# A change to a kernel

A Trainium2 kernel in Tile. Each change is traced through the code before it is run; then its result is given, and at the end why.

## The inputs

From the reference program:

~~~python
kernel_name = 'mk_gnn_preln_d1_gnn_r8_0cdbfd'
_drawn_inputs = setup_inputs
def setup_inputs(seed: int=0):
    np.random.seed(seed)
    _w = jnp.asarray
    def _rec_inputs():
        import jax
        import jax.numpy as jnp
        _gk = jax.random.key(seed)
        x = -0.0008691 + 1 * jax.random.normal(jax.random.fold_in(_gk, 1), (6250, 128), jnp.float32)
        _s = jax.random.randint(jax.random.fold_in(_gk, 2), (100000,), 0, 6250, jnp.int32)
        _d = jax.random.randint(jax.random.fold_in(_gk, 3), (100000,), 0, 6250, jnp.int32)
        _loop = jnp.arange(6250, dtype=jnp.int32)
        src = jnp.concatenate([_s, _d, _loop])
        dst = jnp.concatenate([_d, _s, _loop])
        _o = jnp.argsort(dst, stable=True)
        src = src[_o]
        dst = dst[_o]
        return (x, src, dst)
    x, src, dst = _rec_inputs()
    def _L0_gnn_setup():
        import jax, jax.numpy as jnp
        import numpy as np
        N_NODES = 1250
        N_EDGES = 80000
        IN_CH = 128
        OUT_CH = 128
        key = jax.random.key(seed)
        k1, k2, k3, k4 = jax.random.split(key, 4)
        x = jax.random.normal(k1, (N_NODES, IN_CH), dtype=jnp.float32)
        edge_index = jax.random.randint(k2, (2, N_EDGES), 0, N_NODES, dtype=jnp.int64)
        bound = 1.0 / np.sqrt(2 * IN_CH)
        W = jax.random.uniform(k3, (OUT_CH, 2 * IN_CH), dtype=jnp.float32, minval=-bound, maxval=bound)
        b = jax.random.uniform(k4, (OUT_CH,), dtype=jnp.float32, minval=-bound, maxval=bound)
        return {'x': x, 'W': W, 'b': b, 'edge_index': edge_index}
    _L0_gnn_all = _L0_gnn_setup()
    _L0_gnn_in = {k: v for k, v in _L0_gnn_all.items() if k in ('W', 'b')}
    del _L0_gnn_all
    return {'x': x, 'src': src, 'dst': dst, 'L0_gnn_W': _L0_gnn_in['W'], 'L0_gnn_b': _L0_gnn_in['b']}
def setup_inputs(seed=0):
    import zlib
    import numpy as np
    out = dict(_drawn_inputs(seed))
    spreads = {}
    factors = {}
    for name, (base, spread) in spreads.items():
        noise = np.random.default_rng([zlib.crc32(name.encode()), seed]).standard_normal(out[name].shape)
        drawn = base * np.exp(spread * noise) if base else spread * noise
        out[name] = jnp.asarray(drawn.astype(out[name].dtype))
    for name, factor in factors.items():
        out[name] = (out[name] * factor).astype(out[name].dtype)
    return out
~~~

## The kernel

This version passes the check below. Parts that the changes do not touch are left out, as marked.

~~~python
import math
from contextlib import ExitStack
import concourse.bass as bass
import concourse.tile as tile
from concourse import mybir
from concourse.masks import make_identity
F32 = mybir.dt.float32
BF16 = mybir.dt.bfloat16
I32 = mybir.dt.int32
U32 = mybir.dt.uint32
I16 = mybir.dt.int16
F16 = mybir.dt.float16
F32R = mybir.dt.float32r
AF = mybir.ActivationFunctionType
ALU = mybir.AluOpType
PSUM = bass.MemoryType.PSUM
DRAM = bass.MemoryType.DRAM
P = 128
FMAX = float.fromhex("0x1.fffffep+127")
BMAX = float.fromhex("0x1p+125")
BIG = 1.0e38
EPS = 1e-5
MAGIC = 12582912.0
L = 125
LD = 49
WIN = 1792
REST = 512
LEAST = 256
KL = 440
HEAD = 64
SH = 43
U = 8
GB = 6
LEAD = 16
TL = 10
NEAR = 4
SQ = 25
def divisor_near(n, target, most):
    return min((d for d in range(1, most + 1) if n % d == 0), key=lambda d: abs(d - target))
def gnn_kernel(tc, x, src, dst, W, b, out):
    nc = tc.nc
    N, C = x.shape
    E = src.shape[0]
    Q = N // L
    assert C == P and Q * L == N and Q <= 50 and P * LD >= N and E >= WIN
    SB = divisor_near(E, max(math.isqrt(E), 1 + E // 400), 2048)
    NB = E // SB
    assert NB <= 512
    W2 = WIN
    NBLK = W2 // P
    assert W2 % P == 0
    NS = KL
    NG = NS // U
    assert NS % U == 0
    lo = [b * P * N // E - NEAR for b in range(NBLK)]
    WD = max((b + 1) * P * N // E + NEAR - lo[b] + 1 for b in range(NBLK))
    own = [(max(0, lo[b]), min(LD, lo[b] + WD)) for b in range(NBLK)]
    assert WD % 2 == 1 and all(a < z for a, z in own) and own[0][0] == 0 and own[-1][1] == LD
    assert all(own[b + 1][0] <= own[b][1] for b in range(NBLK - 1)) and 0 < SQ < Q
    KF = 64 + Q
    LASTD = N - (P - 1) * LD
    SPLIT = ((0, L // 16 * 16), (L // 16 * 16, L))
    V = nc.vector
    G_ = nc.gpsimd
    A_ = nc.scalar
    T_ = nc.tensor
    def at(ap, offset, pattern):
        return bass.AP(tensor=ap.tensor, offset=ap.offset + offset, ap=pattern)
    def gather(o, table, idx):
        return G_.indirect_dma_start(out=o, out_offset=None, in_=table,
                                     in_offset=bass.IndirectOffsetOnAxis(ap=idx, axis=0))
    def follow(later, earlier):
        tc.add_manual_dep(later.ins, earlier.ins.name,
                          mybir.DependencyInfo(mybir.DependencyClass.Sync, mybir.DependencyReason.DATA),
                          reason="pace")
    with ExitStack() as ctx:
        const = ctx.enter_context(tc.tile_pool(name="const", bufs=1))
        dram = ctx.enter_context(tc.tile_pool(name="dram", bufs=1, space=DRAM))
        Bt = dram.tile([N, C], F32, name="Bt")
        At = dram.tile([N, C], F32, name="At")
        SelD = dram.tile([KF, Q, L + 1], F16, name="SelD")
        M = dram.tile([P * NS + 1, C], F32, name="M")
        M0 = dram.tile([P * HEAD, C], F32, name="M0")
        rest_list = dram.tile([P * (REST + 8)], I32, name="rest_list")
        M_v = M[:P * NS].rearrange("(p k) c -> p k c", k=NS)
        M0_v = M0.rearrange("(p k) c -> p k c", k=HEAD)
        bad = const.tile([1, 1], I32, name="bad")
        ident = const.tile([P, P], F32, name="ident")
        with ExitStack() as body:
            body.enter_context(tc.manual_schedule())
            keep = body.enter_context(tc.tile_pool(name="keep", bufs=1))
            rows = body.enter_context(tc.tile_pool(name="rows", bufs=GB))
            identb = keep.tile([P, P], BF16, name="identb")
            Bp = keep.tile([L + 1, 2, Q, C], F32R, name="Bp")
            Sel = keep.tile([KF, Q, L + 1], F16, name="Sel")
            TQ = keep.tile([P, NBLK, P], BF16, name="TQ")
            TD = keep.tile([P, NBLK, P], BF16, name="TD")
            TV = keep.tile([P, NBLK, P], BF16, name="TV")
            Vf = [keep.tile([KF, TL * LD], F16, name=f"Vf{i}") for i in range(2)]
            vbias = keep.tile([Q, 3], F32, name="vbias")
            sbias = keep.tile([P, Q], F32, name="sbias")
            dd = keep.tile([P, LD, 1], BF16, name="dd")
            lob = keep.tile([P, NBLK], F32, name="lob")
            far = keep.tile([P, 1], F32, name="far")
            qq = keep.tile([P, Q - SQ, TL], BF16, name="qq")
            jj = keep.tile([P, WD, TL], BF16, name="jj")
            Diff = keep.tile([P, 2, P], F32, name="Diff")
            vs = keep.tile([P, TL // 2 * LD], F32, name="vs")
            ridx = keep.tile([P, NS], I32, name="ridx")
            sdl = keep.tile([P, REST], F32, name="sdl")
            slim = keep.tile([P, NS], F32, name="slim")
            badc = keep.tile([P, 16], F32, name="badc")
            ones = keep.tile([P, P], F32, name="ones")
            ends = keep.tile([P, LD], F32, name="ends")
            last_e = keep.tile([P, LD], I32, name="last_e")
            has = keep.tile([P, LD], F32, name="has")
            rowbase = keep.tile([P, 1], F32, name="rowbase")
            head_i = keep.tile([P, 2], I32, name="head_i")
            head = keep.tile([P, C], F32, name="head")
            tail = keep.tile([P, C], F32, name="tail")
            R48 = keep.tile([P, LD % U, C], F32, name="R48")
# ... lines 122 to 124 left out
            def gather_row():
                k = state["gathered"]
                state["gathered"] = k + 1
                i, j = divmod(k, U)
                if j == 0:
                    Gt[i] = rows.tile([P, U, C], F32, name="G")
                g = gather(Gt[i][:, j], Bt[:, :], ridx[:, k:k + 1])
                if k > LEAD and k % 2 == 0:
                    follow(g, steps[k - LEAD])
            def stream_step():
# ... lines 135 to 139 left out
                G = Gt[i]
# ... lines 141 to 149 left out
            def extract(d):
                g, j = divmod(d, U)
                if j == 0:
                    Rt.append(rows.tile([P, U, C], F32, name="G") if g < LD // U else R48)
                return gather(Rt[g][:, j], M[:, :], last_e[:, d:d + 1])
# ... lines 155 to 158 left out
            def onehots(t):
                if t >= len(tiles):
                    return [], []
                l0, nl = tiles[t]
                h = hots[t % 2]
                if t < 2:
                    oneh[t] = (h.tile([P, NBLK, Q + 1, TL], BF16, name="OHQ"),
                               h.tile([P, NBLK, WD, TL], BF16, name="OHD"))
                    G_.memset(oneh[t][0][:, :, 0], 1.0)
                else:
                    oneh[t] = oneh[t - 2]
                oq, od = oneh[t]
                ls = slice(l0, l0 + nl)
                def each(ap, b0, b1, n):
                    return at(ap, b0 * P + l0, [list(ap.ap[0]), [P, b1 - b0], [0, n], [1, nl]])
                def every(ap, b0, b1, n):
                    return at(ap, 0, [list(ap.ap[0]), [0, b1 - b0], [TL, n], [1, nl]])
                def sgn(a):
                    A_.activation(oq[:, :, a, :nl], TQ[:, :, ls], AF.Sign, scale=2.0, bias=sbias[:, a:a + 1])
                def is_q(b0, b1):
                    V.tensor_tensor(oq[:, b0:b1, SQ + 1:, :nl], each(TQ, b0, b1, Q - SQ), every(qq, b0, b1, Q - SQ),
                                    ALU.is_equal)
                def is_d():
                    V.tensor_tensor(od[:, :, :, :nl], each(TD, 0, NBLK, WD), every(jj, 0, NBLK, WD), ALU.is_equal)
                def val_of():
                    V.tensor_tensor(od[:, :, :, :nl], od[:, :, :, :nl], each(TV, 0, NBLK, WD), ALU.mult)
                def val_last():
                    def all_(ap):
                        return ap.rearrange("p (o b) -> p o b", o=1).to_broadcast([P, LD, NBLK])
                    od_last = oneh["last"] = accp.tile([P, LD, NBLK], BF16, name="od_last")
                    tdl = accp.tile([P, NBLK], BF16, name="tdl")
                    V.tensor_tensor(tdl, TD[:, :, P - 1], lob, ALU.subtract)
                    V.tensor_tensor(od_last, all_(tdl), dd.to_broadcast([P, LD, NBLK]), ALU.is_equal)
                    V.tensor_tensor(od_last, od_last, all_(TV[:, :, P - 1]), ALU.mult)
                half = NBLK // 2
                return [lambda a=a: sgn(a) for a in range(1, SQ + 1)], \
                       [lambda: is_q(0, half), lambda: is_q(half, NBLK), is_d, val_of] + \
                       [val_last] * (t == len(tiles) - 1)
            def products(t, bank):
                if t >= len(tiles):
                    return []
                l0, nl = tiles[t]
                n = cols[t]
                m = n // 2
                st = {}
                f = Vf[t % 2]
                def mat(k, b_, odd):
                    if k == 0 and b_ == 0 and not odd:
                        st["v"] = bank()
                    oq, od = oneh[t]
                    l = 2 * k + odd
                    d0, d1 = own[b_]
                    o = st["v"][64 * odd:64 * odd + Q + 1, k * LD + d0:k * LD + d1]
                    r = at(od, (b_ * WD + d0 - lo[b_]) * TL + l, [list(od.ap[0]), [TL, d1 - d0]])
                    if l0 + l == P - 1:
                        o = st["v"][64 * odd:64 * odd + Q + 1, k * LD:(k + 1) * LD]
                        r = oneh["last"][:, :, b_]
                    T_.matmul(o, oq[:, b_, :, l], r, start=k == 0 and b_ == 0, stop=b_ == NBLK - 1,
                              skip_group_check=True)
                def out_():
                    for r in (0, 64):
                        A_.copy(vs[r:r + Q + 1, :m], st["v"][r:r + Q + 1, :m])
                def diff():
                    for j in range(2):
                        T_.matmul(st["v"][:, j * m:j * m + m], Diff[:, j], vs[:, :m], start=True, stop=True)
                def rows_u():
                    A_.activation(f[:Q, :n], st["v"][:Q, :n], AF.Identity, bias=vbias[:, 0:1])
                def rows_t():
                    A_.activation(st["v"][:Q, :n], st["v"][:Q, :n], AF.Square, bias=vbias[:, 1:2])
                    A_.activation(f[64:64 + Q, :n], st["v"][:Q, :n], AF.Identity, scale=0.5, bias=vbias[:, 2:3])
                return [lambda k=k, b_=b_, o=o: mat(k, b_, o) for k in range(nl // 2) for b_ in range(NBLK)
                        for o in (0, 1)], [out_, diff, rows_u, rows_t]
            with ExitStack() as pre:
                pool = pre.enter_context(tc.tile_pool(name="pre", bufs=1))
                cmp_ = ExitStack()
                hots.append(hotx.enter_context(tc.tile_pool(name="hot0", bufs=1, side="right", reuse_waits="tile")))
                work = cmp_.enter_context(tc.tile_pool(name="work", bufs=3, side="right"))
                qa = pool.tile([P, W2], F32, name="qa")
                kk = pool.tile([P, REST], F32, name="kk")
                q16 = pool.tile([P, W2], BF16, name="q16")
                heads = pool.tile([P, 1], F32, name="heads")
                part0 = pool.tile([P, 2], F32, name="part0")
                w_sb = pool.tile([P, 2 * C], F32, name="w_sb")
                b_sb = pool.tile([1, C], F32, name="b_sb")
                nmr = pool.tile([L, Q], F32, name="nmr")
                bs = pool.tile([1, 2 * P - 1], F32, name="bs")
                lasts_f = sdl[:1, :NB]
                dl = pool.tile([P, WIN], BF16, name="dl")
                ps_d = pre.enter_context(tc.tile_pool(name="ps_d", bufs=1, space=PSUM))
                ps_t = pre.enter_context(tc.tile_pool(name="ps_t", bufs=1, space=PSUM))
                ps_m = pre.enter_context(tc.tile_pool(name="ps_m", bufs=3, space=PSUM))
                dup = ps_d.tile([P, W2], F32, name="dup")
                lasts_i = pool.tile([1, NB], I32, name="lasts_i")
# ... lines 252 to 257 left out
                def load_x(g, engines):
                    n = min(U, Q - g * U)
                    if g not in xg:
                        xg[g] = rows.tile([P, U, C], F32, name="G") if n == U else pool.tile([P, n, C], F32, name="xt")
                    for e, (p0, p1) in zip(engines, SPLIT):
                        e.dma_start(xg[g][p0:p1, :n], x_q[p0:p1, g * U:g * U + n])
# ... lines 264 to 268 left out
                thr = pool.tile([P, 1], F32, name="thr")
                G_.iota(thr, pattern=[[1, 1]], base=0, channel_multiplier=LD, allow_small_or_imprecise_dtypes=True)
                nthr = pool.tile([P, 1], F32, name="nthr")
                G_.iota(nthr, pattern=[[1, 1]], base=1, channel_multiplier=-LD, allow_small_or_imprecise_dtypes=True)
                mid25 = pool.tile([P, 1], F32, name="mid25")
# ... lines 274 to 276 left out
                eps = pool.tile([L, 1], F32, name="eps")
# ... lines 278 to 280 left out
                negid = pool.tile([P, P], F32R, name="negid")
                V.tensor_scalar_mul(negid, ident, -1.0)
                onesb = pool.tile([3, P], BF16, name="onesb")
                V.memset(onesb, 1.0)
                rr = pool.tile([KF, L + 1], F32, name="rr")
                part = pool.tile([KF, 1], F32, name="part")
                on = pool.tile([KF, 2], F32, name="on")
                r64 = pool.tile([KF, L + 1], F32, name="r64")
                cm = pool.tile([KF, L + 1], F16, name="cm")
                G_.iota(rr, pattern=[[1, L + 1]], base=-63, channel_multiplier=0, allow_small_or_imprecise_dtypes=True)
                dg = pool.tile([Q, 2, L + 1], F16, name="dg")
# ... lines 292 to 295 left out
                none = pool.tile([1, 3, C], F32, name="none")
# ... lines 297 to 309 left out
                p = ps_m.tile([P, 512], F32, name="pm")
                T_.matmul(p[:, :NB], ones[:1, :], lasts_f, start=True, stop=True)
                below = pool.tile([P, 1], F32, name="below")
                below_i = pool.tile([P, 1], I32, name="below_i")
                within = pool.tile([P, 1], F32, name="within")
                begin = pool.tile([P, 1], F32, name="begin")
                begin_i = pool.tile([P, 1], I32, name="begin_i")
# ... lines 317 to 320 left out
                dwin = pool.tile([P, WIN], I32, name="dwin")
                swin = pool.tile([P, WIN], I32, name="swin")
                blk = swin[:, :SB]
                gather(blk, dst.rearrange("(b s) -> b s", s=SB), below_i[:, 0:1])
                mids = work.tile([P, W2], BF16, name="mids", bufs=1)
# ... lines 326 to 331 left out
                stats = pool.tile([L, Q, 6], F32, name="stats")
                mv = pool.tile([L, Q, 2], F32, name="mv")
                rstd = pool.tile([L, Q], F32, name="rstd")
                def moments(g):
                    for q in range(g * U, min(g * U + U, Q)):
                        V.bn_stats(stats[:, q], xg[g][:L, q % U])
                def averages(g):
                    for q in range(g * U, min(g * U + U, Q)):
                        V.bn_aggr(mv[:, q], stats[:, q])
                def group(g):
                    return slice(g * U, min(g * U + U, Q))
                def scales_a(g):
                    A_.activation(rstd[:, group(g)], mv[:, group(g), 1], AF.Sqrt, bias=eps)
                def scales_b(g):
                    r = rstd[:, group(g)]
                    V.reciprocal(r, r)
                    V.scalar_tensor_tensor(nmr[:, group(g)], mv[:, group(g), 0], -1.0, r, op0=ALU.mult, op1=ALU.mult)
                w12 = pool.tile([P, C], F32, name="w12")
                V.tensor_sub(w12, w_sb[:, :C], w_sb[:, C:])
                bb = pool.tile([1, 3, C], BF16, name="bb")
                bl = pool.tile([1, C], F32, name="bl")
                b3 = pool.tile([3, 2, C], BF16, name="b3")
# ... lines 354 to 360 left out
                for g in range(3, 7):
                    n = min(U, Q - g * U)
                    xg[g] = rows.tile([P, U, C], F32, name="G") if g < GB else pool.tile([P, n, C], F32, name="xt")
# ... lines 364 to 379 left out
                pb = ps_m.tile([P, 512], F32, name="pm")
                T_.matmul(pb[:1, :P], begin, ident, start=True, stop=True)
                wT = pool.tile([P, 2 * C], F32, name="wT")
                p = ps_m.tile([P, 512], F32, name="pm")
# ... lines 384 to 420 left out
                lower = pool.tile([P, P], F32, name="lower")
# ... lines 422 to 437 left out
                KA = work.tile([P, 64 + W2], I16, name="KA", bufs=1)
                KB = work.tile([P, 64 + W2], I16, name="KB", bufs=1)
                nres = pool.tile([P, 1], F32, name="nres")
                base_i = pool.tile([P, 2], I32, name="base_i")
                def count(e, s):
                    for c0 in range(0, W2, 512):
                        c1 = min(c0 + 512, W2)
                        T_.matmul(dup[:, c0:c1], identb, e[:, c0:c1], start=s == 1, stop=s == SH + 2)
                def shift(s):
                    e = work.tile([P, W2], BF16, name="eq")
                    i1 = KB[:, 65 - s:65 - s + W2] if s % 2 else KA[:, 64 - s:64 - s + W2]
                    V.tensor_tensor(e, KA[:, 64:], i1, ALU.is_equal)
                    count(e, s)
                def deep():
                    s = SH + 1
                    e = work.tile([P, W2], BF16, name="eq")
                    V.memset(e[:, :s], 0.0)
                    V.tensor_tensor(e[:, s:], dl[:, s:], dl[:, :W2 - s], ALU.is_equal)
                    count(e, s)
                def off():
                    e = work.tile([P, W2], BF16, name="eq")
                    V.tensor_scalar(e, mids, far, None, op0=ALU.is_gt)
                    count(e, SH + 2)
                def turned(s, t, b0):
                    g = min(4, NBLK - b0)
                    pt = ps_m.tile([P, 4, P], BF16, name="ptb", tag="pm")
                    for j in range(g):
                        T_.transpose(pt[:, j], s[:, (b0 + j) * P:(b0 + j + 1) * P], identb)
                    if t is TD:
                        for j in range(g):
                            A_.activation(t[:, b0 + j], pt[:, j], AF.Identity, scale=1.0 / 64, bias=lob[:, b0 + j:b0 + j + 1])
                    else:
                        A_.copy(t[:, b0:b0 + g], pt[:, :g])
# ... lines 471 to 474 left out
                def move(i):
                    spans = {9: ((0, REST), (1024, W2 - 512)), 10: ((0, REST),)}.get(i, ((0, W2 - (1 << i)),))
                    for a, z in spans:
                        a1, z1 = a + (1 << i), z + (1 << i)
                        V.tensor_scalar(sh_[:, a:z], pk[:, a1:z1], 1 << (19 + i), None, op0=ALU.bitwise_and)
                        V.copy_predicated(pk[:, a:z], sh_[:, a:z], pk[:, a1:z1])
                def bases():
                    V.tensor_scalar(nres, csum[:, W2 - 1:W2], -1.0, float(W2), op0=ALU.mult, op1=ALU.add)
                    pn = ps_m.tile([P, 512], F32, name="pm")
# ... lines 484 to 493 left out
                def scatter(n):
                    G_.indirect_dma_start(out=rest_list.rearrange("(e o) -> e o", o=1),
                                          out_offset=bass.IndirectOffsetOnAxis(ap=base_i[:, n:n + 1], axis=0),
                                          in_=words[:, n * LEAST:(n + 1) * LEAST], in_offset=None)
                def spread():
                    for n in (1, 0):
                        c = slice(n * LEAST, (n + 1) * LEAST)
                        V.tensor_scalar(words[:, c], pk[:, c], 13, 63, op0=ALU.logical_shift_right, op1=ALU.bitwise_and)
                        V.tensor_tensor(sdl[:, c], words[:, c], kk[:, c], ALU.max)
                        V.tensor_scalar(words[:, c], sdl[:, c], thr, None, op0=ALU.add)
                        V.tensor_scalar(words[:, c], words[:, c], 13, None, op0=ALU.logical_shift_left)
                        V.tensor_scalar(pk[:, c], pk[:, c], 8191, None, op0=ALU.bitwise_and)
                        V.tensor_tensor(words[:, c], words[:, c], pk[:, c], ALU.bitwise_or)
                        scatter(n)
                    nc.sync.dma_start(parts, at(rest_list, 0, [[NS, P], [1, NS + 1]]))
# ... lines 509 to 522 left out
                lw = ln.enter_context(tc.tile_pool(name="lw", bufs=2))
                st = {}
                pts = ps_t.tile([P, 2, 2, P], F32, name="pt")
                def norm(i, j):
                    q = 2 * i + j
                    if j == 0:
                        st["xn", i] = lw.tile([L, 2, C], F32, name="xn")
                        st["pt", i] = pts[:, i % 2]
                    A_.activation(st["xn", i][:, j], xg[q // U][:L, q % U], AF.Identity, scale=rstd[:, q:q + 1],
                                  bias=nmr[:, q:q + 1])
                def turn(i):
                    for j in range(2):
                        T_.transpose(st["pt", i][:, j, :L], st["xn", i][:, j], ident[:L, :L])
                def relu(i):
                    st["hT", i] = lw.tile([P, 2, P], F32, name="hT")
                    A_.activation(st["hT", i][:, :, :L], st["pt", i][:, :, :L], AF.Relu)
                def weigh(i, j):
                    if j == 0:
                        st["pm", i] = ps_m.tile([P, 2, 2 * C], F32, name="pm")
                    pm = st["pm", i]
                    T_.matmul(pm[:L, j], st["hT", i][:, j, :L], wT, start=j == 0, stop=False, skip_group_check=True)
                    if j == 1:
                        T_.matmul(pm[:L, :, C:], onesb[:, :L], b3, start=False, stop=False, skip_group_check=True)
                def keep_all(i):
                    if i % 2 == 0:
                        st["ba", i // 2] = lw.tile([L, 4, 2 * C], F32, name="ba", bufs=2)
                    A_.copy(st["ba", i // 2][:, i % 2 * 2:i % 2 * 2 + 2], st["pm", i][:L])
                def piece(i, e):
                    A_.copy(Bp[:L, e, 2 * i:2 * i + 2], st["pm", i][:L, :, :C])
                def less(i, e):
                    T_.matmul(st["pm", i][:L, :, :C], negid[:L, :L], Bp[:L, e, 2 * i:2 * i + 2], start=False,
                              stop=True, skip_group_check=True)
                def store(i):
                    if i % 2 or i == NH - 1:
                        q0, q1 = i // 2 * 4, 2 * i + 2
                        for o, c in ((Bt_q, 0), (At_q, C)):
                            for p0, p1 in SPLIT:
                                nc.sync.dma_start(o[p0:p1, q0:q1], st["ba", i // 2][p0:p1, :q1 - q0, c:c + C])
                NH = Q // 2
                made = {"ln": 0}
                def step():
                    i = made["ln"]
                    made["ln"] = i + 1
                    def on(d):
                        return 0 <= i - d < NH
                    if on(5):
                        piece(i - 5, 1)
                    if on(4):
                        piece(i - 4, 0)
                        keep_all(i - 4)
                        store(i - 4)
                    if on(2):
                        relu(i - 2)
                    if on(0):
                        norm(i, 0)
                        norm(i, 1)
                    if on(1):
                        turn(i - 1)
                    if on(3):
                        weigh(i - 3, 0)
                        weigh(i - 3, 1)
                    if on(4):
                        less(i - 4, 0)
                STEPS = NH + 5
                for _ in range(6):
                    step()
                A_.activation(dlf, dwin, AF.Relu, bias=nthr)
                V.tensor_scalar(qa, swin, -62.0, 0.008, op0=ALU.add, op1=ALU.mult)
                V.tensor_scalar_add(qa, qa, MAGIC)
                V.tensor_scalar_add(q16, qa, -MAGIC)
                V.tensor_scalar(dl, dlf, float(LD + 2), 64.0, op0=ALU.min, op1=ALU.mult)
                for g in (4, 5, 6):
                    V.memset(xg[g][:L, 0, 0:1], 0.0)
                    load_x(g, (nc.sync, nc.sync))
                V.memset(KA[:, :64], -1.0)
                V.memset(KB[:, :64], -1.0)
                V.tensor_tensor(KA[:, 64:], dl, q16, ALU.add)
                V.tensor_copy(KB[:, 64:], KA[:, 63:63 + W2])
                scales_b(3)
                signs, vals = onehots(0)
                early = [(s, t, b0) for s, t in ((q16, TQ), (dl, TD)) for b0 in range(0, NBLK, 4)]
                tests = [lambda s=s: shift(s) for s in range(1, SH + 1)] + [deep, off]
                V.tensor_tensor(mids, dl, mids, ALU.subtract)
                for n, f in enumerate(tests):
                    f()
                    if n == 6:
                        A_.activation(mids, mids, AF.Square)
                    if n % 14 == 8:
                        step()
                    elif n % 5 == 2 and early:
                        turned(*early.pop(0))
                    if n >= 20 and n % 5 == 0:
                        for g in signs[n - 20:n - 15]:
                            g()
                    if n in (12, 24, 36):
                        moments(3 + n // 12)
                        averages(3 + n // 12)
                        scales_a(3 + n // 12)
                    if n in (14, 26, 38):
                        scales_b(3 + n // 12)
                assert not early
                for g in signs[25:]:
                    g()
                cmp_.close()
                late = pre.enter_context(tc.tile_pool(name="late", bufs=1, side="right", reuse_waits="tile"))
                first = late.tile([P, W2], BF16, name="first")
                res = late.tile([P, W2], BF16, name="res")
                val = late.tile([P, W2], BF16, name="val")
                csum = late.tile([P, W2], F16, name="csum")
                A_.activation(val, dl, AF.Square, scale=1.0 / 64, bias=mid25)
                V.tensor_scalar(first, val, (LD / 2) ** 2, None, op0=ALU.is_le)
                V.scalar_tensor_tensor(res, dup, 0.0, first, op0=ALU.is_gt, op1=ALU.mult)
                V.tensor_scalar(val, res, -1.0, 1.0, op0=ALU.mult, op1=ALU.add)
                V.tensor_tensor_scan(csum, val, val, 0.0, op0=ALU.add, op1=ALU.max)
                for _ in range(3):
                    step()
                bases()
                V.scalar_tensor_tensor(pk, dl, 128.0, swin, op0=ALU.mult, op1=ALU.add)
                V.scalar_tensor_tensor(sh_, csum, float(1 << 19), res, op0=ALU.mult, op1=ALU.mult)
                V.tensor_tensor(pk, pk, sh_, ALU.bitwise_or)
# ... lines 643 to 648 left out
                V.tensor_tensor(first, first, res, ALU.subtract)
                V.scalar_tensor_tensor(dlf, q16, float(-L), swin, op0=ALU.mult, op1=ALU.add)
                V.scalar_tensor_tensor(val, dlf, float(-L), first, op0=ALU.add, op1=ALU.mult)
                for b0 in range(0, NBLK, 4):
                    turned(val, TV, b0)
                for f in vals[:3]:
                    f()
                V.tensor_scalar(ridx, parts[:, 1:], 8191, None, op0=ALU.bitwise_and)
                vals[3]()
                bank0 = ps_m.tile([P, 512], F32, name="pm")
                mats, rest = products(0, lambda: bank0)
                for f in mats + rest:
                    f()
                parted()
                V.scalar_tensor_tensor(q16[:, 1:], dl[:, 1:], 1.0, dl[:, :WIN - 1], op0=ALU.mult, op1=ALU.is_lt,
                                       accum_out=badc[:, 0:1])
                V.scalar_tensor_tensor(q16[:, 1:], dl[:, 1:], -64.0, dl[:, :WIN - 1], op0=ALU.add, op1=ALU.is_gt,
                                       accum_out=badc[:, 2:3])
                V.tensor_tensor(bs[:, P:], bs[:, 1:P], bs[:, :P - 1], ALU.subtract)
                V.tensor_scalar(q16[:1, :P - 1], bs[:, P:], float(WIN), None, op0=ALU.is_ge, op1=ALU.add,
                                accum_out=badc[:1, 3:4])
                V.tensor_scalar(badc[:1, 4:5], bs[:, P - 1:P], float(E - WIN), None, op0=ALU.is_lt)
                V.tensor_scalar(badc[:1, 6:7], bs[:, 0:1], 0.0, None, op0=ALU.is_gt)
                for c, t, n, v in ((5, nmr, Q, float.fromhex("0x1p10")), (7, w_sb, 2 * C, float.fromhex("0x1p90")), (9, b_sb, C, float.fromhex("0x1p90"))):
                    o = badc[:t.shape[0], c:c + 1]
                    o2 = badc[:t.shape[0], c + 6:c + 7]
                    V.tensor_scalar(q16[:t.shape[0], :n], t, v, None, op0=ALU.is_le, op1=ALU.add, accum_out=o)
                    V.tensor_scalar(q16[:t.shape[0], :n], t, -v, None, op0=ALU.is_ge, op1=ALU.add, accum_out=o2)
                    for a in (o, o2):
                        V.tensor_scalar(a, a, -1.0, float(n), op0=ALU.mult, op1=ALU.add)
                while state["gathered"] < LEAD:
                    gather_row()
            with ExitStack() as main:
                accp = main.enter_context(tc.tile_pool(name="accp", bufs=1, reuse_waits="tile"))
                acc = accp.tile([P, P * LD], F32, name="acc")
                hots.append(hotx.enter_context(tc.tile_pool(name="hot1", bufs=1, side="right", reuse_waits="tile")))
                mid = ExitStack()
                ohp = mid.enter_context(tc.tile_pool(name="ohp", bufs=3, reuse_waits="tile"))
                two = mid.enter_context(tc.tile_pool(name="two", bufs=2, reuse_waits="tile"))
                ps_z = mid.enter_context(tc.tile_pool(name="ps_z", bufs=3, space=PSUM, reuse_waits="tile"))
                ps_s = mid.enter_context(tc.tile_pool(name="ps_s", bufs=2, space=PSUM, reuse_waits="tile"))
                ps_v = mid.enter_context(tc.tile_pool(name="ps_v", bufs=1, space=PSUM, reuse_waits="tile"))
                pairs = [(t, i) for t in range(len(tiles)) for i in range(0, Q, 2)]
                NP_ = Q // 2
                def z_and_onehot(t, i):
                    n = cols[t]
                    oh = ohp.tile([L + 1, 2, 512], F32R, name="oh")
                    for j in range(2):
                        z = ps_z.tile([L + 1, 512], F32, name="z")
                        T_.matmul(z[:, :n], Sel[:, i + j], Vf[t % 2][:, :n], start=True, stop=True)
                        A_.activation(oh[:, j, :n], z[:, :n], AF.Relu)
                    return oh
                def some(fs, left):
                    for f in fs[:math.ceil(len(fs) / max(left, 1))]:
                        fs.pop(0)()
                def last_rows():
                    st = {}
                    n8 = math.ceil(LD / 8) * 8
                    def flags():
                        st["v"] = two.tile([P, REST + n8], F32, name="found", bufs=1)
                        st["i"] = two.tile([P, n8], U32, name="where", bufs=1)
                        G_.iota(st["v"][:, REST:], pattern=[[1, n8]], base=1, channel_multiplier=0,
                                allow_small_or_imprecise_dtypes=True)
                        V.tensor_tensor(st["v"][:, :REST - 1], sdl[:, :REST - 1], sdl[:, 1:], ALU.not_equal)
                        V.tensor_copy(st["v"][:, REST - 1:REST], sdl[:, REST - 1:])
                    def flagged():
                        V.tensor_tensor(st["v"][:, :REST - 1], st["v"][:, :REST - 1], sdl[:, :REST - 1], ALU.mult)
                    def find(a):
                        V.max_index(st["i"][:, a:a + 8], st["v"][:, REST + a:REST + a + 8], st["v"])
                    def rows_of_m():
                        V.tensor_copy(ends, st["i"][:, :LD])
                        V.tensor_scalar(has, ends, float(REST), None, op0=ALU.is_lt)
                        V.tensor_scalar(ends, ends, rowbase, float(-P * NS), op0=ALU.add, op1=ALU.add)
                        V.scalar_tensor_tensor(has, ends, 0.0, has, op0=ALU.min, op1=ALU.mult)
                        V.tensor_scalar_add(last_e, has, float(P * NS))
                    return [flags, flagged] + [lambda a=a: find(a) for a in range(0, n8, 8)] + [rows_of_m]
                def add_x():
                    for p0, p1, g, n in ((0, P - 16, LD, 4), (P - 16, P - 1, LD, 4), (P - 1, P, LASTD, 2)):
                        m = g * C // n
                        assert m * n == g * C and m <= 2048
                        G_.dma_start(at(xa, 0, [[xa.ap[0][0], P], [m, n], [1, m]])[p0:p1],
                                     at(x, p0 * LD * C, [[LD * C, p1 - p0], [m, n], [1, m]]), accum_op=ALU.add, max_dma_last_dim=4 * m)
                oh = z_and_onehot(*pairs[0])
                soon, hot_fs = list(onehots(1)), [[], []]
                mats, rest = [], []
                def due(k):
                    return min(NS, int(1.6 * min(k, NP_) + 1.45 * max(k - NP_, 0)))
                xa = None
                acc2 = None
                fixed, extracted, headed = 0, 0, False
                lasts = last_rows()
                for k, (t, i) in enumerate(pairs):
                    n = cols[t]
                    left = NP_ - i // 2
                    if i == 0:
                        acc2 = two.tile([P, 2, 512], F32, name="acc2")
                        if t == len(tiles) - 1:
                            hotx.close()
                            fin = main.enter_context(tc.tile_pool(name="fin", bufs=3, side="right",
                                                                  reuse_waits="tile"))
                            xa = fin.tile([P, LD, C], F32, name="xa", bufs=1)
                            for p0, p1, d0, g in ((0, P - 16, 0, LD), (P - 16, P - 1, 0, LD), (P - 1, P, 0, LASTD)):
                                nc.sync.dma_start(xa[p0:p1, d0:d0 + g], at(At, p0 * LD * C, [[LD * C, p1 - p0], [1, g * C]]))
                            nc.sync.dma_start(xa[P - 1:P, LASTD:], at(At, 0, [[LD * C, 1], [1, (LD - LASTD) * C]]))
                        new_products = products(t + 1, lambda: ps_v.tile([P, 512], F32, name="pv"))
                        mats, rest = new_products or ([], [])
                        if t:
                            hot_fs = list(onehots(t + 2))
                    if t == 0 and i == 20:
                        hot_fs = list(onehots(2))
                    if (t or not (soon[0] or soon[1])) and i // 2 % 2 == 0:
                        some(mats, (left - 8) / 2)
                    nxt = z_and_onehot(*pairs[k + 1]) if k + 1 < len(pairs) else None
                    for f in rest[:1 if not mats and rest else 0]:
                        rest.pop(0)()
                    ps = ps_s.tile([P, 2, 512], F32, name="ps")
                    for j in range(2):
                        for e in range(2):
                            T_.matmul(ps[:, j, :n], Bp[:, e, i + j], oh[:, j, :n], start=e == 0, stop=e == 1)
                    if i == 0:
                        maxed = V.tensor_copy(acc2[:, :, :n], ps[:, :, :n])
                    else:
                        maxed = V.tensor_tensor(acc2[:, :, :n], acc2[:, :, :n], ps[:, :, :n], ALU.max)
                    while state["ran"] < due(k + 1):
                        stream_step()
                        if state["gathered"] < NS:
                            gather_row()
                    if state["ran"] >= HEAD + 2 * U and not headed:
                        gather(head, M0[:, :], head_i[:, 1:2])
                        headed = True
                    if state["ran"] == NS and not fixed:
                        nc.sync.dma_start(tail[1:], state["prev"][:P - 1])
                        fixed = k
                    elif fixed and k == fixed + 2:
                        V.scalar_tensor_tensor(head, tail, slim[:, 0:1], head, op0=ALU.min, op1=ALU.max)
                        G_.indirect_dma_start(out=M[:, :],
                                              out_offset=bass.IndirectOffsetOnAxis(ap=head_i[:, 0:1], axis=0),
                                              in_=head, in_offset=None)
                    elif fixed and k > fixed + 2 and k % 2:
                        for d in range(extracted, min(extracted + 4, LD)):
                            g = extract(d)
                            if d == extracted:
                                follow(g, maxed)
                        extracted = min(extracted + 4, LD)
                    if xa is not None and i == 30:
                        add_x()
                    some(soon[0], 10 - i // 2)
                    some(soon[1], 8 - i // 2)
                    some(hot_fs[0], left - 5)
# ... lines 798 to 800 left out
                    if i == Q - 2:
                        c0 = tiles[t][0] * LD
                        V.tensor_tensor(acc[:, c0:c0 + n].rearrange("p (k two d) -> p two k d", two=2, d=LD),
                                        *(acc2[:, j, :n].rearrange("p (two k d) -> p two k d", two=2, d=LD)
                                          for j in range(2)), ALU.max)
                    if k % 6 == 0 and k > 2 * NP_ and lasts:
                        lasts.pop(0)()
                assert state["ran"] == NS and fixed + 2 < len(pairs)
                for d in range(extracted, LD):
                    extract(d)
                mid.close()
                ps_f = main.enter_context(tc.tile_pool(name="ps_f", bufs=4, space=PSUM, reuse_waits="tile"))
                p = ps_f.tile([P, 4, P], F32, name="pf")
                T_.matmul(p[:1, 0, :16], ones[:, :1], badc, start=True, stop=True)
                acc_v = acc.rearrange("c (p d) -> c d p", d=LD)
                for d0 in range(0, LD, U):
                    g = min(U, LD - d0)
                    o = fin.tile([P, U, C], F32, name="o", bufs=3)
                    for j0 in range(0, g, 4):
                        j1 = min(j0 + 4, g)
                        pf = ps_f.tile([P, 4, P], F32, name="pf")
                        for j in range(j0, j1):
                            T_.transpose(pf[:, j - j0], acc_v[:, d0 + j], ident)
                        V.tensor_tensor(o[:, j0:j1], Rt[d0 // U][:, j0:j1], pf[:, :j1 - j0], ALU.max)
                    if d0 == 0:
                        bsum = fin.tile([1, 1], F32, name="bsum", bufs=1)
                        V.tensor_reduce(bsum, p[:1, 0, :16], axis=mybir.AxisListType.X, op=ALU.add)
                        V.tensor_copy(bad, bsum)
                    V.tensor_add(o[:, :g], o[:, :g], xa[:, d0:d0 + g])
                    if d0 + g <= LASTD:
                        parts = ((0, P, g),)
                    else:
                        parts = ((0, P - 16, g), (P - 16, P - 1, g), (P - 1, P, LASTD - d0))
                    for e, (p0, p1, n) in zip((nc.sync, A_, A_), parts):
                        if n > 0:
                            e.dma_start(at(out, (p0 * LD + d0) * C, [[LD * C, p1 - p0], [1, n * C]]), o[p0:p1, :n])
        EB = divisor_near(E, P, P)
        beyond = nc.values_load(bad[0:1, 0:1], min_val=0, max_val=1 << 24)
        with tc.If(beyond > 0):
            with tc.tile_pool(name="any", bufs=1) as pool, tc.tile_pool(name="any2", bufs=2) as work, \
                    tc.tile_pool(name="ps_a", bufs=2, space=PSUM) as ps_a:
                BT = pool.tile([P, N], F32, name="BT")
                best = pool.tile([P, N], F32, name="best")
                V.memset(best, -FMAX)
                for n in range(Q):
                    t = work.tile([L, C], F32, name="t")
                    nc.sync.dma_start(t, Bt[n * L:(n + 1) * L, :])
                    p = ps_a.tile([P, P], F32, name="pa")
                    T_.transpose(p[:, :L], t, ident[:L, :L])
                    V.tensor_copy(BT[:, n * L:(n + 1) * L], p[:, :L])
                sd = pool.tile([1, 2, EB], I32, name="sd")
# ... lines 852 to 859 left out
                for n in range(Q):
                    R = work.tile([L, C], F32, name="R")
                    a = work.tile([L, C], F32, name="a")
                    xo = work.tile([L, C], F32, name="xo")
                    none = work.tile([L, C], F32, name="none")
                    mask = work.tile([L, C], I32, name="mask")
                    nc.sync.dma_start(a, At[n * L:(n + 1) * L, :])
                    nc.sync.dma_start(xo, x[n * L:(n + 1) * L, :])
                    p = ps_a.tile([P, P], F32, name="pa")
# ... lines 869 to 875 left out
_INS = ["x", "src", "dst", "L0_gnn_W", "L0_gnn_b"]
def kernel(**inputs):
# ... lines 878 to 882 left out
    for name in _INS:
        a = np.ascontiguousarray(inputs[name])
        arrays[f"in_{name}"] = a
        args.append(nc.dram_tensor(f"in_{name}", a.shape, mybir.dt.from_np(a.dtype), kind="ExternalInput").ap())
    args.append(nc.dram_tensor("out_x", inputs["x"].shape, F32, kind="ExternalOutput").ap())
# ... lines 888 to 892 left out
~~~

## The check

Each version is built for the chip and then run in the instruction-level simulator with its race detector on. The run must end, and the outputs must be finite and agree with the reference within bounds. A version can fail by a data race, a semaphore race, a deadlock, NaN or inf, wrong values, a read of memory that it has not written, or a refusal by the build. The simulator fills memory that was never written with NaN and refuses most reads of bytes that still belong to an earlier tile. Tile gives a tile its slot at its first write; tiles of one tag take their slots in the order in which the code first writes them, while other ready work may be reordered; a deadlock over slots is found when the kernel is built.

## Change 1, to the kernel above

~~~diff
--- before.py
+++ after.py
@@ -34,7 +34,7 @@
 LEAD = 16
 TL = 10
 NEAR = 4
-SQ = 25
+SQ = 37
 def divisor_near(n, target, most):
     return min((d for d in range(1, most + 1) if n % d == 0), key=lambda d: abs(d - target))
 def gnn_kernel(tc, x, src, dst, W, b, out):
@@ -190,9 +190,8 @@
                     V.tensor_tensor(tdl, TD[:, :, P - 1], lob, ALU.subtract)
                     V.tensor_tensor(od_last, all_(tdl), dd.to_broadcast([P, LD, NBLK]), ALU.is_equal)
                     V.tensor_tensor(od_last, od_last, all_(TV[:, :, P - 1]), ALU.mult)
-                half = NBLK // 2
                 return [lambda a=a: sgn(a) for a in range(1, SQ + 1)], \
-                       [lambda: is_q(0, half), lambda: is_q(half, NBLK), is_d, val_of] + \
+                       [lambda: is_q(0, NBLK), is_d, val_of] + \
                        [val_last] * (t == len(tiles) - 1)
             def products(t, bank):
                 if t >= len(tiles):
@@ -576,17 +575,17 @@
                     if on(0):
                         norm(i, 0)
                         norm(i, 1)
-                    if on(1):
-                        turn(i - 1)
                     if on(3):
                         weigh(i - 3, 0)
                         weigh(i - 3, 1)
                     if on(4):
                         less(i - 4, 0)
+                    if on(1):
+                        turn(i - 1)
                 STEPS = NH + 5
                 for _ in range(6):
                     step()
-                A_.activation(dlf, dwin, AF.Relu, bias=nthr)
+                V.tensor_scalar(dlf, dwin, nthr, 0.0, op0=ALU.add, op1=ALU.max)
                 V.tensor_scalar(qa, swin, -62.0, 0.008, op0=ALU.add, op1=ALU.mult)
                 V.tensor_scalar_add(qa, qa, MAGIC)
                 V.tensor_scalar_add(q16, qa, -MAGIC)
@@ -611,18 +610,16 @@
                         step()
                     elif n % 5 == 2 and early:
                         turned(*early.pop(0))
-                    if n >= 20 and n % 5 == 0:
-                        for g in signs[n - 20:n - 15]:
-                            g()
+                    if n >= 18 and n % 2 == 0:
+                        for g in signs[:3]:
+                            signs.pop(0)()
                     if n in (12, 24, 36):
                         moments(3 + n // 12)
                         averages(3 + n // 12)
                         scales_a(3 + n // 12)
                     if n in (14, 26, 38):
                         scales_b(3 + n // 12)
-                assert not early
-                for g in signs[25:]:
-                    g()
+                assert not early and not signs
                 cmp_.close()
                 late = pre.enter_context(tc.tile_pool(name="late", bufs=1, side="right", reuse_waits="tile"))
                 first = late.tile([P, W2], BF16, name="first")
@@ -651,10 +648,10 @@
                 V.scalar_tensor_tensor(val, dlf, float(-L), first, op0=ALU.add, op1=ALU.mult)
                 for b0 in range(0, NBLK, 4):
                     turned(val, TV, b0)
-                for f in vals[:3]:
+                for f in vals[:2]:
                     f()
                 V.tensor_scalar(ridx, parts[:, 1:], 8191, None, op0=ALU.bitwise_and)
-                vals[3]()
+                vals[2]()
                 bank0 = ps_m.tile([P, 512], F32, name="pm")
                 mats, rest = products(0, lambda: bank0)
                 for f in mats + rest:
@@ -722,17 +719,29 @@
                         V.scalar_tensor_tensor(has, ends, 0.0, has, op0=ALU.min, op1=ALU.mult)
                         V.tensor_scalar_add(last_e, has, float(P * NS))
                     return [flags, flagged] + [lambda a=a: find(a) for a in range(0, n8, 8)] + [rows_of_m]
-                def add_x():
-                    for p0, p1, g, n in ((0, P - 16, LD, 4), (P - 16, P - 1, LD, 4), (P - 1, P, LASTD, 2)):
-                        m = g * C // n
-                        assert m * n == g * C and m <= 2048
-                        G_.dma_start(at(xa, 0, [[xa.ap[0][0], P], [m, n], [1, m]])[p0:p1],
-                                     at(x, p0 * LD * C, [[LD * C, p1 - p0], [m, n], [1, m]]), accum_op=ALU.add, max_dma_last_dim=4 * m)
+                def load_some():
+                    d0 = adds[-1][1] if adds else 0
+                    d1 = min(d0 + XG, LD)
+                    xo = fin.tile([P, XG, C], F32, name="xo", bufs=2)
+                    for o, ap in ((xa[:, d0:d1], At), (xo[:, :d1 - d0], x)):
+                        for p0, p1, g in ((0, P - 16, d1), (P - 16, P - 1, d1), (P - 1, P, min(d1, LASTD))):
+                            if g > d0:
+                                nc.sync.dma_start(o[p0:p1, :g - d0],
+                                                  at(ap, (p0 * LD + d0) * C, [[LD * C, p1 - p0], [1, (g - d0) * C]]))
+                        g = max(d0, LASTD)
+                        if d1 > g:
+                            nc.sync.dma_start(o[P - 1:P, g - d0:], at(ap, 0, [[LD * C, 1], [1, (d1 - g) * C]]))
+                    adds.append((d0, d1, xo))
+                def add_some(n):
+                    d0, d1, xo = adds[n]
+                    V.tensor_add(xa[:, d0:d1], xa[:, d0:d1], xo[:, :d1 - d0])
                 oh = z_and_onehot(*pairs[0])
                 soon, hot_fs = list(onehots(1)), [[], []]
                 mats, rest = [], []
                 def due(k):
                     return min(NS, int(1.6 * min(k, NP_) + 1.45 * max(k - NP_, 0)))
+                XG = 13
+                adds = []
                 xa = None
                 acc2 = None
                 fixed, extracted, headed = 0, 0, False
@@ -747,9 +756,6 @@
                             fin = main.enter_context(tc.tile_pool(name="fin", bufs=3, side="right",
                                                                   reuse_waits="tile"))
                             xa = fin.tile([P, LD, C], F32, name="xa", bufs=1)
-                            for p0, p1, d0, g in ((0, P - 16, 0, LD), (P - 16, P - 1, 0, LD), (P - 1, P, 0, LASTD)):
-                                nc.sync.dma_start(xa[p0:p1, d0:d0 + g], at(At, p0 * LD * C, [[LD * C, p1 - p0], [1, g * C]]))
-                            nc.sync.dma_start(xa[P - 1:P, LASTD:], at(At, 0, [[LD * C, 1], [1, (LD - LASTD) * C]]))
                         new_products = products(t + 1, lambda: ps_v.tile([P, 512], F32, name="pv"))
                         mats, rest = new_products or ([], [])
                         if t:
@@ -790,8 +796,10 @@
                             if d == extracted:
                                 follow(g, maxed)
                         extracted = min(extracted + 4, LD)
-                    if xa is not None and i == 30:
-                        add_x()
+                    if fixed and k - fixed in (11, 15):
+                        add_some((k - fixed) // 4 - 2)
+                    if fixed and k - fixed in (3, 7, 11, 15):
+                        load_some()
                     some(soon[0], 10 - i // 2)
                     some(soon[1], 8 - i // 2)
                     some(hot_fs[0], left - 5)
@@ -805,7 +813,7 @@
                                           for j in range(2)), ALU.max)
                     if k % 6 == 0 and k > 2 * NP_ and lasts:
                         lasts.pop(0)()
-                assert state["ran"] == NS and fixed + 2 < len(pairs)
+                assert state["ran"] == NS and tiles[-1][0] == pairs[fixed][0] * TL and adds[-1][1] == LD
                 for d in range(extracted, LD):
                     extract(d)
                 mid.close()
@@ -815,7 +823,9 @@
                 acc_v = acc.rearrange("c (p d) -> c d p", d=LD)
                 for d0 in range(0, LD, U):
                     g = min(U, LD - d0)
-                    o = fin.tile([P, U, C], F32, name="o", bufs=3)
+                    if d0 in (16, 32):
+                        add_some(1 + d0 // 16)
+                    o = fin.tile([P, U, C], F32, name="o", bufs=2)
                     for j0 in range(0, g, 4):
                         j1 = min(j0 + 4, g)
                         pf = ps_f.tile([P, 4, P], F32, name="pf")
~~~

### Trace

1. The hunks, in order.
- `SQ` 25→37: `qq` becomes [P,13,10]; `sgn` writes `oq` columns 1..37 from `sbias[:, a]`; `is_q` writes columns 38..50.
- `is_q` is one call over 14 blocks; `vals` has 3 entries.
- `turn(i-1)` moves to the end of `step`: PSUM `pts`, tag `xn`.
- `dlf` comes from VectorE instead of ScalarE.
- `signs` are popped three at a time from n=18.
- `vals` indices shift by one.
- `add_x` is replaced by `load_some`/`add_some`: new tag `xo` (bufs=2), `xa` loaded in chunks.
- The whole-tile `xa` loads go; new triggers on `k - fixed`; new assert.
- Final loop: two late adds, `o` bufs 3→2.

2. Constants. N=6250, E=206250, Q=50, NBLK=14, LASTD=6250−127·49=27. The definition of `tiles` is left out. With TL=10 over 128 columns it gives 13 tiles, the last starting at 120, and 325 pairs.

3. Are all `oq` columns written? Column 0 comes from the memset, 1..37 from `sgn`, 38..50 from `is_q`: 51 columns, matching Q+1. `sbias` has 50 columns, so a=37 is in bounds. `is_q(0, 14)` has output 14×13×nl, with `each(TQ,0,14,13)` and `every(qq,0,14,13)` of the same counts, all bf16 in SBUF from partition 0. The fills of `sbias`, `qq` and `Diff` are left out. In the printed lines the split appears only through the name `SQ`, and `0 < SQ < Q` holds.

4. Can `sgn` read `TQ` before it is written? `tests` has 43+2=45 entries, n=0..44. `turned` runs at n%5==2 unless n%14==8: n=2, 7, 12, 17, then 27, 32, 37, 42 (22 goes to `step`). The first four entries of `early` are `TQ` at b0=0, 4, 8, 12, finished at n=17. The first `sgn` is traced at n=18, after the last `TQ` write, so Tile has the ScalarE read-after-write edge. Even n from 18 to 44 gives 14 trips, room for 42 calls; 37 are used up at n=42. Eight `turned` calls empty `early`, so the new assert holds.

5. `vals`. For t=0 the list is `is_q`, `is_d`, `val_of`. `vals[:2]` reads `TQ` and `TD`; `vals[2]` reads `TV` after `turned(val, TV, b0)`. In the main loop `some(soon[0], 10 - i // 2)` divides by `max(left, 1)` and drains 37 entries by i//2=9; `mats` at t=0 is gated by `not (soon[0] or soon[1])`. `some(hot_fs[0], left - 5)` drains by left=6, inside the tile. The line that drains `hot_fs[1]` is left out.

6. The moved `turn`. In step i, `relu(i-2)` reads `pts[:, i%2]`, and `turn(i-1)` writes `pts[:, (i-1)%2]`, last read by `relu(i-3)` a step earlier and next read by `relu(i-1)` a step later. At i=1: `turn(0)` writes half 0; i=2: `relu(0)` reads half 0, `turn(1)` writes half 1. At i=25: `turn(24)`; i=26: `relu(24)`. Both halves lie in one 2 KiB bank. The Trainium skill, "PSUM — Partial Sum Buffer", warns that two engines on one bank and quadrant collide even at different columns; here both accesses are to the single tile `pts`, whose same-bank pairs Tile serialises. Slots: `norm(i)` needs the `xn` slot of i−2, freed by `turn(i-2)` at the end of step i−1, still earlier in the trace. `weigh` and `less` do not depend on `turn(i-1)`, so no cycle forms.

7. `dlf`. `Relu(dwin + nthr)` equals add then max with 0.0. `dwin` is int32 below 6250, exact in the fp32 datapath; `nthr` is one fp32 [P,1] pointer scalar written by the iota, beside an immediate. There is one tensor input, starting at partition 0. Its reader `V.tensor_scalar(dl, dlf, ...)` is now on the same engine; the Trainium skill, "VectorE: DVE Perf Modes", says such a read-after-write needs a semaphore, and Tile generates that from the traced dependency.

8. When is `fixed` set? `due(301)` = int(40+1.45·276) = 440; `due(300)` = int(438.75) = 438. So `ran == NS` first holds at k=300, pair (12, 0), the same trip on which `fin` and `xa` are created. The assert reads 120 == 12·10. Loads fall at k=303, 307, 311, 315, all below 325.

9. Chunks: (0,13), (13,26), (26,39), (39,49); `adds[-1][1]` is 49. Partitions 0..126 get each chunk whole; the highest address, (126·49+49)·128, is inside the tensor. Partition 127:
- (0,13), (13,26): g=13, 26, whole; the filler is skipped since d1 ≤ 27.
- (26,39): one real row (node 6249), then `o[127:128, 1:]`, 12 rows from offset 0.
- (39,49): no real row; filler `o[127:128, 0:]` on `xo[:, :10]`, 10 rows against 10·C.
Every byte that `add_some` reads in `xa` and `xo` is loaded. The filler rows are finite and never stored, because the last partition stores `LASTD - d0` rows. All DMAs are fp32 to fp32 plain copies on the sync queue. `At` is a DRAM pool tile whose stores were traced in the `pre` block.

10. `xo` slots. Load 0 takes slot A, load 1 slot B. At k=311 `add_some(11//4-2 = 0)` is traced before load 2 reuses A; at k=315 `add_some(1)` precedes load 3 in B. Each add waits on an earlier load, and loads 2 and 3 wait on earlier adds, so the sync queue and VectorE do not deadlock each other.

11. Does the final loop read `xa` before its add? d0=0, 8, 16 read rows below 24, added by chunks 0 and 1. `add_some(2)` at d0=16 covers 26..38 before d0=24 reads 24..31. `add_some(3)` at d0=32 covers 39..48 before that group reads 32..39. Each chunk is added once, so `xa` = `At` + `x` as before. With `o` at two slots, group d0=16 waits on the stores of d0=0, which sit behind no later dependency.

12. SBUF bytes per partition at the last tile, from printed tiles, padded to 32: const 544; `keep` about 88,256 (`Bp` 51,200, `Sel` 12,600, `TQ/TD/TV` 10,752, the rest about 13,700); `rows` 24,576; `accp` 25,088+1,376+32 = 26,496; `ohp` 12,288; `two` 8,192+2,272+224 = 10,688; `fin` 25,088+13,312+8,192+32 = 46,624. The sum is 209,472. The Trainium skill, "SBUF — State Buffer", gives about 208 KiB usable, 212,992 bytes, which leaves about 3,500. The `hot` pools are closed by `hotx.close()` before `fin` opens. PSUM use is unchanged.

13. Weighing. No certain fault was found. The possible ones rank: a space refusal, with the printed total 3.5 KB under the limit; then wrong values, should an omitted fill not follow `SQ`. The riskiest new access is `add_some` reading partition 127 of `xo` in chunks 2 and 3, closed by `nc.sync.dma_start(o[P - 1:P, g - d0:], ...)`. The forecast is that this version builds and passes.

Verdict before the run: it passes the check (chance of passing: 77 in 100).

### Result

The version passed the check. It also gave the right result on a Trainium2 chip.

## Why change 1 passed

A near version read memory that it had not written, or went out of bounds:

~~~text
RuntimeError: Attempt to read data for sbuf tensor OHQ_495 (id: 101) accessed memory that's partially uninitialized
~~~

From that version to this one:

~~~diff
--- before.py
+++ after.py
@@ -611,7 +611,7 @@
                     elif n % 5 == 2 and early:
                         turned(*early.pop(0))
-                    if n >= 20 and n % 5 == 0:
-                        for g in signs[n - 20:n - 15]:
-                            g()
+                    if n >= 18 and n % 2 == 0:
+                        for g in signs[:3]:
+                            signs.pop(0)()
                     if n in (12, 24, 36):
                         moments(3 + n // 12)
@@ -620,7 +620,5 @@
                     if n in (14, 26, 38):
                         scales_b(3 + n // 12)
-                assert not early
-                for g in signs[30:]:
-                    g()
+                assert not early and not signs
                 cmp_.close()
                 late = pre.enter_context(tc.tile_pool(name="late", bufs=1, side="right", reuse_waits="tile"))
~~~

The weakest place was the ScalarE-written part of `OHQ` for tile 0. Column 0 comes from the memset, columns 1..`SQ` from `sgn`, the rest from `is_q`, and `mat` reads all 51 through `oq[:, b_, :, l]`. Raising `SQ` to 37 lengthens `signs` to 37 calls, and each must be traced once. The new loop pops three on each even n from 18 to 44, 14 trips with room for 42, and `assert not early and not signs` would stop the build on a leftover.

The near version kept `signs[n - 20:n - 15]` at n=20, 25, 30, 35, 40, which covers entries 0..24, then ran `signs[30:]`. Entries 25..29, columns 26..30, were never written. The message names `OHQ_495` as partially uninitialized but not the reader; it is likely the first matmul of `products(0, ...)`. The original kernel has the same loop: with `SQ = 25` five slices of five cover the list, and its tail `signs[25:]` starts where the slices end, so it leaves no gap; the near version's tail starts five entries later.

The rule comes from the code and the message: every byte a matmul operand covers must be written before the read. No chip run of the near version is shown; stale columns would likely enter the product there.

The trace in hindsight. The forecast was right. Steps 3 and 4 decided it: all 51 columns have a writer, and 14 trips of three exhaust the 37 `signs` at n=42, after the `TQ` writes end at n=17. Steps 2 and 8 rested on an assumed `tiles` and on the left-out `stream_step`; step 3 on unprinted fills of `sbias`, `qq` and `Diff`; step 5 on the omitted drain of `hot_fs[1]`; step 12 summed printed tiles alone. The pass settles both doubts ranked in step 13: the build found space, and the omitted fills work with `SQ = 37`. The chip run gave the right result as well.

To carry over. When a constant that splits a tile's columns between two writers changes, and one writer's calls are issued from a list in hand-placed slices, count that the slices cover every entry and that all columns are written before the first whole-width read.
